# A change to a kernel

A Trainium2 kernel in Tile for eight cores. Each change is traced through the code before it is run; then its result is given, and at the end why.

## The inputs

From the reference program:

~~~python
kernel_name = 'mk_xattn_ffn_d2_seqx_r4_952b55'
~~~

The reference program's inputs, by name, type and shape, before any split over the cores:

~~~text
x: bfloat16 [8, 256, 256]
ctx_1024: bfloat16 [8, 256, 256]
L0_ffn_w_gate: bfloat16 [768, 256]
L0_ffn_w_up: bfloat16 [768, 256]
L0_ffn_w_down: bfloat16 [256, 768]
L1_xattn_Wq: bfloat16 [256, 256]
L1_xattn_bq: bfloat16 [256]
L1_xattn_Wk: bfloat16 [256, 256]
L1_xattn_bk: bfloat16 [256]
L1_xattn_Wv: bfloat16 [256, 256]
L1_xattn_bv: bfloat16 [256]
L1_xattn_Wo: bfloat16 [256, 256]
L1_xattn_bo: bfloat16 [256]
L1_ffn_W1: bfloat16 [8, 256, 512]
L1_ffn_b1: bfloat16 [8, 512]
L1_ffn_W2: bfloat16 [8, 512, 256]
L1_ffn_b2: bfloat16 [8, 256]
L1_ffn_Wr: bfloat16 [256, 8]
L1_ffn_br: bfloat16 [8]
~~~

## The kernel

This version passes the check below.

~~~python
from concourse import mybir
import numpy as np
import ml_dtypes
BF = mybir.dt.bfloat16
F = mybir.dt.float32
I16 = mybir.dt.int16
I32 = mybir.dt.int32
U16 = mybir.dt.uint16
ALU = mybir.AluOpType
AX = mybir.AxisListType
ACT = mybir.ActivationFunctionType
CORES = ("core_a", "core_b", "hbm")
QMAX = 32767.0
NEG = -1.0e30
NEGF = 0.2786
BOUND2 = 57600.0
def input_shard_spec():
    return {
        "x": (CORES, None, None),
        "ctx_1024": (CORES, None, None),
        "L0_ffn_w_gate": (CORES, None),
        "L0_ffn_w_up": (CORES, None),
        "L0_ffn_w_down": (CORES, None),
    }
def _mask():
    m = np.full((32, 32), NEG, np.float32)
    for s in range(2):
        for q in range(16):
            for k in range(q + 1):
                m[s * 16 + q, s * 16 + k] = 0.0
    return np.tile(m, (4, 8)).astype(ml_dtypes.bfloat16)
def _consts(nc):
    ident = nc.inline_tensor(np.eye(128, dtype=np.float32).astype(ml_dtypes.bfloat16), name="c_ident")
    identf = nc.inline_tensor(np.eye(128, dtype=np.float32), name="c_identf")
    mask = nc.inline_tensor(_mask(), name="c_mask")
    sel = nc.inline_tensor(np.ones((1, 128), np.float32), name="c_sel")
    blk = nc.inline_tensor(np.repeat(np.eye(4, dtype=np.float32), 32, axis=0).astype(ml_dtypes.bfloat16), name="c_blk")
    desc = nc.inline_tensor(np.tile(np.arange(8, 0, -1, dtype=np.float32), (128, 2)), name="c_desc")
    return ident, identf, mask, sel, desc, blk
def kernel(tc, ins, outs):
    nc = tc.nc
    out = outs[0]
    mm = nc.tensor.matmul
    V = nc.vector
    A = nc.scalar
    P = nc.gpsimd
    x, ctx = ins["x"], ins["ctx_1024"]
    c_ident, c_identf, c_mask, c_sel, c_desc, c_blk = _consts(nc)
    E = mybir.EngineType
    with (
        tc.manual_schedule(engines={E.PE, E.DVE, E.Activation, E.Pool, E.SP}),
        tc.sbuf_pool(name="sb", bufs=1) as sp,
        tc.sbuf_pool(name="rot", bufs=3) as rp,
        tc.psum_pool(name="ps2", bufs=2) as pp2,
        tc.psum_pool(name="ps1", bufs=4) as pp1,
    ):
        def sb(shape, dt, name):
            return sp.tile(shape, dt, name=name)
        def ps2(dt=F):
            return pp2.tile([128, 2, 512 if dt is F else 1024], dt, name="w2b", tag="w2b")
        def ps1(dt=F):
            return pp1.tile([128, 512 if dt is F else 1024], dt, name="w1b", tag="w1b")
        xt = sb([128, 2, 256], BF, "xt")
        ct = sb([128, 2, 256], BF, "ct")
        ctp = sb([128, 2, 16, 32], BF, "ctp")
        ident = sb([128, 128], BF, "ident")
        mask = sb([128, 256], BF, "mask")
        vA = sb([128, 8, 4, 32], BF, "vA")
        wraw = sb([96, 3, 256], BF, "wraw")
        identf = sb([128, 128], F, "identf")
        sel = sb([1, 128], F, "sel")
        desc = sb([128, 2, 8], F, "desc")
        blk = sb([128, 4], BF, "blk")
        wx = sb([128, 4, 2, 256], BF, "wx")
        bst = sb([1, 2, 256], BF, "bst")
        bqk = sb([1, 2, 16, 32], BF, "bqk")
        bvo = sb([1, 2, 256], BF, "bvo")
        wr = sb([128, 2, 8], BF, "wr")
        br = sb([1, 8], BF, "br")
        b1 = sb([32, 128], BF, "b1")
        b2 = sb([8, 256], BF, "b2")
        w1 = sb([128, 8, 2, 512], BF, "w1")
        w2 = sb([128, 8, 4, 256], BF, "w2")
        ones = sb([128, 512], BF, "ones")
        mhalf = sb([128, 2, 1], F, "mhalf")
        xnp = sb([128, 2, 16, 32], BF, "xnp")
        wqT = sb([128, 2, 2, 16, 32], BF, "wqT")
        V1 = sb([128, 2, 16, 17], BF, "V1")
        gst = sb([1, 7], F, "gst")
        P.memset(mhalf[:], -0.5)
        P.memset(ctp[:, :, :, 16:32], 0.0)
        P.memset(xnp[:, :, :, 16:32], 0.0)
        P.memset(wqT[:], 0.0)
        V.memset(vA[:, :, :, 16:32], 1.0)
        V.memset(ones[:], 1.0)
        V.memset(bqk[:], 0.0)
        V.memset(bqk[:, 1, :, 16:17], 1.0)
        V.memset(V1[:, :, :, 16:17], 1.0)
        V.memset(gst[:], 0.0)
        def load(eng, dst, src):
            eng.dma_start(out=dst, in_=src)
        S = nc.sync
        load(S, xt[:], x[0].rearrange("(t p) c -> p t c", p=128))
        load(A, ct[:], ctx[0].rearrange("(t p) c -> p t c", p=128))
        load(S, ident[:], c_ident[:])
        load(A, wraw[:, 0], ins["L0_ffn_w_up"][:, :])
        load(S, wraw[:, 1], ins["L0_ffn_w_gate"][:, :])
        load(S, wraw[0:96, 2], ins["L0_ffn_w_down"].rearrange("o (q c) -> q o c", q=3))
        load(S, mask[:], c_mask[:])
        for i in range(4):
            for t in range(2):
                base = 128 * t + 32 * i
                load(S, vA[:, 4 * t : 4 * t + 4, i, 0:16], ctx[0, base : base + 32, :].rearrange("(g s) (h d) -> (s h) g d", s=8, d=16))
        for n, nm in enumerate(("bq", "bk")):
            load(S, bst[:, n], ins["L1_xattn_" + nm].rearrange("(o c) -> o c", o=1))
        for n, nm in enumerate(("Wq", "Wk", "Wv", "Wo")):
            load(S, wx[:, n], ins["L1_xattn_" + nm].rearrange("(t p) c -> p t c", p=128))
        def load1(e, k):
            load(S, w1[:, e, k], ins["L1_ffn_W1"][e, 128 * k : 128 * k + 128, :])
        def load2(e, k):
            load(S, w2[:, e, 2 * k : 2 * k + 2], ins["L1_ffn_W2"][e, 256 * k : 256 * k + 256, :].rearrange("(k p) f -> p k f", p=128))
        load(S, identf[:], c_identf[:])
        load(S, sel[:], c_sel[:])
        load(S, blk[:], c_blk[:])
        for n, nm in enumerate(("bv", "bo")):
            load(S, bvo[:, n], ins["L1_xattn_" + nm].rearrange("(o c) -> o c", o=1))
        for e in range(5):
            for k in range(2):
                load1(e, k)
        def load_rest():
            load(S, b1[:], ins["L1_ffn_b1"].rearrange("e (k f) -> (e k) f", f=128))
            load(S, b2[:], ins["L1_ffn_b2"][:, :])
            load(S, desc[:].rearrange("p a b -> p (a b)"), c_desc[:])
            load(S, wr[:], ins["L1_ffn_Wr"].rearrange("(k p) e -> p k e", p=128))
            load(S, br[:], ins["L1_ffn_br"].rearrange("(o c) -> o c", o=1))
            for e in range(5, 8):
                for k in range(2):
                    load1(e, k)
        def load_w2(lo, hi):
            for e in range(lo, hi):
                for k in range(2):
                    load2(e, k)
        gu_all = sb([128, 4, 8, 96], BF, "gu_all")
        dn_all = sb([128, 6, 8, 32], BF, "dn_all")
        evs = [sb([1, 8, 2 if r == 1 else 1], F, f"ev{r}") for r in range(6)]
        every = [sb([128, 8, 256], BF, f"every{t}") for t in range(2)]
        with tc.collective(
            replica_groups=[list(range(8))],
            shared_outs=[gu_all[:], dn_all[:]] + [e[:] for e in every + evs],
            sems=10,
        ) as cc:
            def bcast(dst, src, sem, pat):
                cc.remote_dma_broadcast_einops(dst, src, remote_sem=cc.sems[sem], repeat=pat)
                cc.wait_inc(cc.sems[sem], 16, acquire=[dst])
            def warm(n, after=None):
                w = ps1()
                if after is not None:
                    mm(w[:, 0:1], lhsT=ident[:], rhs=after, start=True, stop=True)
                for _ in range(n):
                    mm(w[:, 0:256], lhsT=ident[:], rhs=ones[:, 0:256], start=True, stop=True)
            def warm2(n):
                w = ps2()
                for _ in range(n):
                    mm(w[:, 0, 0:256], lhsT=ident[:], rhs=ident[:, 0:1].to_broadcast([128, 256]), start=True, stop=True)
            def stats(src, tag):
                st = sb([128, 2, 6], F, "st" + tag)
                mv = sb([128, 2, 2], F, "mv" + tag)
                rs = sb([128, 2, 1], F, "rs" + tag)
                for t in range(2):
                    V.bn_stats(st[:, t], src[:, t])
                for t in range(2):
                    V.bn_aggr(mv[:, t], st[:, t])
                V.tensor_scalar(rs[:], mv[:, :, 1:2], 1e-5, None, ALU.add)
                P.tensor_tensor(rs[:], rs[:], mhalf[:], ALU.pow)
                return mv, rs
            def transpose_tok(src, w):
                for k in range(2):
                    for t in range(2):
                        nc.tensor.transpose(w[:, 256 * k + 128 * t : 256 * k + 128 * t + 128], src[:, t, 128 * k : 128 * k + 128], ident[:])
            def transpose_two(src, dst):
                for k in range(2):
                    w = ps1(BF)
                    for t in range(2):
                        nc.tensor.transpose(w[:, 128 * t : 128 * t + 128], src[:, t, 128 * k : 128 * k + 128], ident[:])
                    if k:
                        V.tensor_copy(dst[:, k], w[:, 0:256])
                    else:
                        A.copy(dst[:, k], w[:, 0:256])
            kT = sb([128, 16, 64], BF, "kT")
            qT = sb([128, 64, 16], BF, "qT")
            cT = sb([128, 2, 256], BF, "cT")
            for t in range(2):
                A.copy(ctp[:, t, :, 0:16], ct[:, t].rearrange("p (h d) -> p h d", d=16))
            xf = sb([128, 256], F, "xf")
            A.copy(xf[:], xt[:, 1])
            mv0, rs0 = stats(xt[:], "0")
            def k_heads(t):
                V.transpose(kT[:, :, 32 * t : 32 * t + 32], ctp[:, t])
            def norm0(t):
                V.tensor_scalar(xnp[:, t, :, 0:16], xt[:, t].rearrange("p (h d) -> p h d", d=16), mv0[:, t, 0:1], rs0[:, t], ALU.subtract, ALU.mult)
            def q_heads(t):
                V.transpose(qT[:, 32 * t : 32 * t + 32].rearrange("p s h -> p h s"), xnp[:, t])
            sps = [ps1() for _ in range(4)]
            warm2(8)
            for s in sps:
                mm(s[:, 0:256], lhsT=ident[:], rhs=mask[:], start=True, stop=False, skip_group_check=True)
            k_heads(0)
            k_heads(1)
            norm0(0)
            norm0(1)
            q_heads(0)
            q_heads(1)
            wv3 = wraw[:].rearrange("p m (b k) -> p (m b) k", k=32)
            am = sb([96, 24], F, "am")
            ws = sb([96, 24], F, "ws")
            wri = sb([96, 24], F, "wri")
            wq = sb([96, 24, 32], F, "wq")
            def w_max(m):
                V.tensor_reduce(am[:, 8 * m : 8 * m + 8], wv3[:, 8 * m : 8 * m + 8], AX.X, ALU.max, apply_absolute_value=True)
            wi = sb([96, 24, 32], I16, "wi")
            wc = sb([96, 24, 32], F, "wc")
            wd = sb([96, 24, 32], BF, "wd")
            wdv = wd[:].rearrange("p (m k b) d -> p m k (b d)", m=3, k=2)
            wT = sb([128, 3, 2, 96], BF, "wT")
            def w_by(dst, src, by, lo, hi):
                b = slice(8 * lo, 8 * hi)
                P.tensor_tensor(dst[:, b], src[:, b], by[:, b].unsqueeze(2).to_broadcast([96, 8 * (hi - lo), 32]), ALU.mult)
            def w_scale(lo, hi):
                b = slice(8 * lo, 8 * hi)
                V.tensor_scalar(ws[:, b], am[:, b], 1.0 / 7.0, 1e-12, ALU.mult, ALU.max)
                V.reciprocal(wri[:, b], ws[:, b])
            def w_round(lo, hi):
                b = slice(8 * lo, 8 * hi)
                V.tensor_scalar(wi[:, b], wq[:, b], 7.0, -8.0, ALU.min, ALU.max)
            def w_back(lo, hi):
                b = slice(8 * lo, 8 * hi)
                A.copy(wc[:, b], wi[:, b])
                w_by(wd, wc, ws, lo, hi)
            def w_turn(lo, hi, w):
                for m in range(lo, hi):
                    for k in range(2):
                        c = (2 * (m - lo) + k) * 96
                        nc.tensor.transpose(w[:, c : c + 96], wdv[:, m, k], ident[0:96, 0:96])
                A.copy(wT[:, lo:hi].rearrange("p m k i -> p (m k i)"), w[:, 0 : 192 * (hi - lo)])
            fence = sb([128, 4], BF, "fence")
            PT = sb([128, 4, 8, 32], BF, "PT")
            nmx = sb([128, 4, 8], BF, "nmx")
            pe = sb([128, 4, 8, 32], BF, "pe")
            def scores(i, t):
                s = sps[i]
                for g in range(4 * t, 4 * t + 4):
                    for j in range(4):
                        cols = slice(g * 8 + 2 * j, g * 8 + 2 * j + 2)
                        mm(
                            s[32 * j : 32 * j + 32, 32 * g : 32 * g + 32],
                            lhsT=qT[32 * i : 32 * i + 16, cols, :].rearrange("p s h -> p (s h)"),
                            rhs=kT[32 * i : 32 * i + 16, :, cols].rearrange("p h s -> p s h"),
                            start=False, stop=False, tile_position=(32 * i, 32 * j), skip_group_check=True,
                        )
            def row_max(i):
                s = sps[i]
                V.tensor_reduce(nmx[:, i], s[:, 0:256].rearrange("p (g k) -> p g k", k=32), AX.X, ALU.max, negate=True)
            def soft(i):
                s = sps[i]
                mm(
                    s[:, 0:256].rearrange("p (g k) -> p g k", k=32), lhsT=ident[:],
                    rhs=nmx[:, i].unsqueeze(2).to_broadcast([128, 8, 32]), start=False, stop=True, skip_group_check=True,
                )
                A.activation(pe[:, i].rearrange("p g k -> p (g k)"), s[:, 0:256], ACT.Exp, scale=0.25)
            def ptrans(i):
                V.transpose(PT[:, i].rearrange("p g k -> p (g k)"), pe[:, i].rearrange("p g k -> p (g k)"))
            def av(i):
                for g in range(8):
                    for j in range(4):
                        mm(
                            ops[j // 2][32 * i : 32 * i + 32, j % 2, 32 * g : 32 * g + 32],
                            lhsT=vA[32 * j : 32 * j + 32, g, i, :],
                            rhs=PT[32 * j : 32 * j + 32, i, g, :],
                            start=True, stop=True, tile_position=(32 * j, 32 * i),
                        )
            for t in range(2):
                for i in range(4):
                    scores(i, t)
            w_max(0)
            for i in range(4):
                row_max(i)
            for i in range(4):
                soft(i)
            ops = [ps2(), ps2()]
            for i in range(4):
                ptrans(i)
                av(i)
            w_max(1)
            oT = sb([128, 16, 8, 4, 2], BF, "oT")
            for j in range(4):
                src = ops[j // 2][:, j % 2, 0:256].rearrange("p (g s q) -> p g s q", g=8, s=2)
                dst = oT[:, :, :, j, :].rearrange("p q g s -> p g s q")
                if j // 2:
                    A.copy(dst, src)
                else:
                    V.tensor_copy(dst, src)
            P.tensor_copy(bqk[:, :, :, 0:16], bst[:].rearrange("p n (h d) -> p n h d", d=16))
            w_scale(0, 2)
            w_by(wq, wv3, wri, 0, 2)
            x1 = sb([128, 2, 256], F, "x1")
            rden = sb([128, 16, 2], F, "rden")
            at = sb([128, 16, 2, 32], BF, "at")
            x1v = x1[:].rearrange("p t (q d) -> p q t d", q=16)
            for b in range(2):
                qs = slice(8 * b, 8 * b + 8)
                V.transpose(at[:, qs].rearrange("p q t d -> p (q t d)"), oT[:, qs].rearrange("p q g j s -> p (q g j s)"))
            w_round(0, 2)
            A.copy(wc[:, 0:16], wi[:, 0:16])
            w_by(wd, wc, ws, 0, 1)
            w = ps1(BF)
            transpose_tok(ct, w)
            A.copy(cT[:].rearrange("p k s -> p (k s)"), w[:, 0:512])
            V.reciprocal(rden[:], at[:, :, :, 16])
            for b in range(2):
                qs = slice(8 * b, 8 * b + 8)
                V.tensor_tensor(x1v[:, qs], at[:, qs, :, 0:16], rden[:, qs].unsqueeze(3).to_broadcast([128, 8, 2, 16]), ALU.mult)
            V.tensor_tensor(x1[:, 0], x1[:, 0], xt[:, 0], ALU.add)
            P.tensor_tensor(x1[:, 1], x1[:, 1], xf[:], ALU.add)
            w_by(wd, wc, ws, 1, 2)
            w_turn(0, 2, ps1(BF))
            bcast(gu_all[:], wT[:, 0:2].rearrange("p m k i -> p (m k) i"), 0, "R p k i -> S p k R i")
            wvoT = sb([128, 2, 2, 256], BF, "wvoT")
            b1T = sb([128, 32], F, "b1T")
            KT = sb([128, 4, 256], BF, "KT")
            bcol = sb([128, 2, 4], F, "bcol")
            bvT = sb([128, 2], BF, "bvT")
            bob = sb([128, 256], F, "bob")
            k2m = sb([1, 1], F, "k2m")
            def prep_w(n, alone=1):
                w = ps1(BF) if alone else ps2(BF)[:, 0]
                transpose_tok(wx[:, n], w)
                if n < 2:
                    A.copy(wqT[:, n, :, :, 0:16], w[:, 0:512].rearrange("p (k h d) -> p k h d", k=2, d=16))
                else:
                    A.copy(wvoT[:, n - 2], w[:, 0:512].rearrange("p (k c) -> p k c", k=2))
            def prep_bias():
                w = ps1()
                for n in range(2):
                    for hg in range(4):
                        mm(w[:, 4 * n + hg : 4 * n + hg + 1], lhsT=bqk[:, n, 4 * hg : 4 * hg + 4].rearrange("p h d -> p (h d)"), rhs=ones[0:1, 0:1], start=True, stop=True)
                for k in range(2):
                    mm(w[:, 8 + k : 9 + k], lhsT=bvo[0:1, 0, 128 * k : 128 * k + 128], rhs=ones[0:1, 0:1], start=True, stop=True)
                A.copy(bcol[:].rearrange("p n g -> p (n g)"), w[:, 0:8])
                A.copy(bvT[:], w[:, 8:10])
            def proj(dst_ps, n, src, hg):
                o = dst_ps[:, 256 * (hg % 2) : 256 * (hg % 2) + 256]
                for k in range(2):
                    mm(o, lhsT=wqT[:, n, k, 4 * hg : 4 * hg + 4].rearrange("p h d -> p (h d)"), rhs=src[:, k], start=(k == 0), stop=(k == 1))
                return o
            def prep_kv():
                for hp in range(2):
                    w = ps1()
                    o = [proj(w, 1, cT, hg) for hg in (2 * hp, 2 * hp + 1)]
                    for b in range(2):
                        hg = 2 * hp + b
                        A.activation(KT[:, hg], o[b], ACT.Identity, bias=bcol[:, 1, hg : hg + 1])
            def prep_v():
                w = ps1()
                for t in range(2):
                    for k in range(2):
                        mm(w[:, 256 * t : 256 * t + 256], lhsT=cT[:, k, 128 * t : 128 * t + 128], rhs=wvoT[:, 0, k], start=(k == 0), stop=(k == 1))
                A.copy(V1[:, :, :, 0:16], w[:].rearrange("p (t h d) -> p t h d", t=2, d=16))
            def prep_o():
                w = ps2(BF)
                nc.tensor.transpose(w[:, 0, 0:32], b1[:], ident[0:32, 0:32])
                A.copy(b1T[:], w[:, 0, 0:32])
                w = ps2()[:, 0]
                mm(w[:, 0:256], lhsT=ones[0:1, 0:128], rhs=bvo[:, 1], start=True, stop=False)
                for k in range(2):
                    mm(w[:, 0:256], lhsT=bvT[:, k : k + 1].to_broadcast([128, 128]), rhs=wvoT[:, 1, k], start=False, stop=(k == 1))
                A.copy(bob[:], w[:, 0:256])
            sqs = sb([128, 4, 256], BF, "sqs")
            ncol = sb([128, 2], F, "ncol")
            def square(src):
                V.tensor_tensor(sqs[:], src[:], src[:], ALU.mult)
            def norm_mm(n):
                w = ps1()
                norm_mms(w)
                norm_col(w, n)
            def norm_mms(w):
                for hg in range(4):
                    for t in range(2):
                        mm(w[:, 8 * hg + 4 * t : 8 * hg + 4 * t + 4], lhsT=sqs[:, hg, 128 * t : 128 * t + 128], rhs=blk[:], start=True, stop=True)
            def norm_col(w, n):
                V.tensor_reduce(ncol[:, n : n + 1], w[:, 0:32], AX.X, ALU.max)
            def norm_max(n, dst):
                w = ps1()
                nc.tensor.transpose(w[0:1, 0:128], ncol[:, n : n + 1], identf[:])
                V.tensor_reduce(dst[:], w[0:1, 0:128], AX.X, ALU.max)
            prep_bias()
            prep_w(1)
            prep_w(0)
            prep_w(2)
            prep_kv()
            def local_max(loc, n, r):
                tp = ps2()[:, 0]
                for f in range(n):
                    nc.tensor.transpose(tp[0:1, 128 * f : 128 * f + 128], loc[:, f : f + 1], identf[:])
                V.tensor_reduce(gslot(r), tp[0:1, 0 : 128 * n].rearrange("p (f q) -> p f q", f=n), AX.X, ALU.max)
            def gslot(r):
                lo = r + (r > 1)
                return gst[:, lo : lo + 1 + (r == 1)]
            def share_max(r):
                bcast(evs[r][:], gslot(r), 2 + r, "R p f -> S p R f")
            def send_max(loc, n, r):
                local_max(loc, n, r)
                share_max(r)
            def spread(n, r):
                gp = ps2()
                mm(gp[:, 0, 0 : 8 * n], lhsT=sel[:], rhs=evs[r][:].rearrange("p r f -> p (r f)"), start=True, stop=True)
                return gp[:, 0]
            def unit(gp, n, floor, u, inv):
                V.tensor_scalar(junk[:, 0:n], gp[:, 0:n], 1.0 / QMAX, floor, ALU.mult, ALU.max, accum_out=u)
                V.reciprocal(inv, u)
            junk = sb([128, 16], F, "junk")
            def scal(name):
                return sb([128, 1], F, name)[:]
            def floor_over(s, tag):
                f = sb([128, 1], F, "fl" + tag)
                V.reciprocal(f[:], s)
                V.tensor_scalar(f[:], f[:], 1e-12, None, ALU.mult)
                return f[:]
            mv1, rs1 = stats(x1[:], "1")
            yc = sb([128, 2, 256], F, "yc")
            for t in range(2):
                V.tensor_scalar(yc[:, t], x1[:, t], mv1[:, t, 0:1], None, ALU.subtract)
            am1 = sb([128, 2], F, "am1")
            V.tensor_reduce(am1[:], yc[:], AX.X, ALU.max, apply_absolute_value=True)
            lm = sb([128, 1], F, "lm0")
            lj = sb([128, 2], F, "lj0")
            V.tensor_tensor_reduce(lj[:], am1[:], rs1[:].rearrange("p t o -> p (t o)"), 1.0, 0.0, ALU.mult, ALU.max, accum_out=lm[:])
            send_max(lm, 1, 0)
            xn1 = sb([128, 2, 256], F, "xn1")
            for t in range(2):
                V.tensor_scalar(xn1[:, t], yc[:, t], rs1[:, t], None, ALU.mult)
            prep_v()
            xp = [ps1(), ps1()]
            for t in range(2):
                for k in range(2):
                    nc.tensor.transpose(xp[k][:, 128 * t : 128 * t + 128], xn1[:, t, 128 * k : 128 * k + 128], identf[:])
            square(KT)
            w_max(2)
            w_scale(2, 3)
            w_by(wq, wv3, wri, 2, 3)
            s1, i1 = scal("s1"), scal("i1")
            unit(spread(1, 0), 8, 1e-12, s1, i1)
            warm(8)
            xi = sb([128, 2, 256], I16, "xi")
            xq = sb([128, 2, 256], BF, "xq")
            V.tensor_scalar(xi[:, 0], xp[0][:, 0:256], i1, None, ALU.mult)
            A.activation(xi[:, 1], xp[1][:, 0:256], ACT.Copy, scale=i1)
            for k in range(2):
                V.tensor_copy(xq[:, k], xi[:, k])
            S.dma_start(out=fence[0:1, 0:4], in_=xq[0:1, 0, 0:4])
            load_rest()
            w_round(2, 3)
            w_back(2, 3)
            fl2 = floor_over(s1, "2")
            guv = gu_all[:].rearrange("p (m k) r i -> p m k (r i)", m=2)
            p01 = [[ps1(), ps1()] for _ in range(2)]
            p2 = ps2()
            def piece(m, p):
                return p01[p][m][:] if p < 2 else p2[:, m]
            for m in (1, 0):
                for p in range(3):
                    for c in (2 * p, 2 * p + 1):
                        for k in range(2):
                            mm(piece(m, p)[:, 256 * (c % 2) : 256 * (c % 2) + 256], lhsT=guv[:, m, k, 128 * c : 128 * c + 128], rhs=xq[:, k], start=(k == 0), stop=(k == 1))
            w_turn(2, 3, ps2(BF)[:, 0])
            lgp = sb([128, 2, 3], F, "lgp")
            lg = sb([128, 2], F, "lg")
            for p in range(3):
                V.tensor_reduce(lgp[:, 0, p : p + 1], piece(1, p), AX.X, ALU.min, negate=True)
                V.tensor_reduce(lgp[:, 1, p : p + 1], piece(1, p), AX.X, ALU.max)
            V.tensor_reduce(lg[:], lgp[:], AX.X, ALU.max)
            send_max(lg, 2, 1)
            bcast(dn_all[:], wT[:, 2].rearrange("p k (q o) -> p (k q) o", q=3), 1, "R p k i -> S p k R i")
            lup = sb([128, 3], F, "lup")
            lu = sb([128, 1], F, "lu")
            nu = sb([128, 3, 512], I16, "nu")
            ng = sb([128, 2, 512], I16, "ng")
            th = sb([128, 3, 512], F, "th")
            nsg = sb([128, 2, 512], U16, "nsg")
            nf = sb([128, 3, 512], I16, "nf")
            ff = sb([128, 3, 512], F, "ff")
            gt = sb([128, 1], BF, "gt")
            fi = sb([128, 512], I32, "fi")
            ng2 = sb([128, 512], I32, "ng2")
            nsg2 = sb([128, 512], I32, "nsg2")
            w2i = sb([128, 512], I16, "w2i")
            ngs = [ng[:, 0], ng[:, 1], ng2[:]]
            nsgs = [nsg[:, 0], nsg[:, 1], nsg2[:]]
            nmax = sb([128, 1], I16, "nmax")
            nsgm = sb([128, 1], U16, "nsgm")
            flag3 = sb([1, 1], I32, "flag3")
            l4 = sb([128, 3], F, "l4")
            l4m = sb([128, 1], F, "l4m")
            ug, ig, hsg, gpos, thm, fm, r3, fl3, u3, i3, uu, iu = (
                scal(n_) for n_ in ("ug", "ig", "hsg", "gpos", "thm", "fm", "r3", "fl3", "u3", "i3", "uu", "iu")
            )
            for p in range(3):
                V.tensor_reduce(lup[:, p : p + 1], piece(0, p), AX.X, ALU.max, apply_absolute_value=True)
            gp = spread(2, 1)
            V.tensor_scalar(junk[:, 0:16], gp[:, 0:16], 1.0 / QMAX, fl2, ALU.mult, ALU.max, accum_out=ug)
            V.tensor_scalar(junk[:, 0:8], gp[:, 1:16:2], 1.0, -3.0e38, ALU.mult, ALU.max, accum_out=gpos)
            V.reciprocal(ig, ug)
            V.tensor_reduce(lu[:], lup[:], AX.X, ALU.max)
            V.tensor_scalar(hsg, ug, s1, 0.5, ALU.mult, ALU.mult)
            V.tensor_scalar(nmax[:], gpos, ig, None, ALU.mult)
            send_max(lu, 1, 2)
            A.activation(ng[:, 0], piece(1, 0), ACT.Copy, scale=ig)
            A.activation(thm, nmax[:], ACT.Tanh, scale=hsg)
            for p, nxt in ((0, 2), (2, 1), (1, None)):
                A.activation(th[:, p], ngs[p], ACT.Tanh, scale=hsg)
                if nxt:
                    A.activation(ngs[nxt], piece(1, nxt), ACT.Copy, scale=ig)
            P.tensor_scalar(w2i[:], th[:, 2], 32768.0, 1.0, ALU.mult, ALU.mult)
            P.tensor_scalar(nsg2[:], w2i[:], 32768.0, 1.0, ALU.add, ALU.mult)
            P.tensor_scalar(nsg[:, 1], th[:, 1], 32768.0, 32768.0, ALU.mult, ALU.add)
            P.tensor_tensor(fi[:], ng2[:], nsg2[:], ALU.mult)
            V.tensor_scalar(r3, ug, s1, 1.0 / 65536.0, ALU.mult, ALU.mult)
            V.reciprocal(fl3, r3)
            V.tensor_scalar(fl3, fl3, 1e-12, None, ALU.mult)
            V.tensor_scalar(nsgm[:], thm, 32768.0, 32768.0, ALU.mult, ALU.add)
            V.tensor_tensor(fm, nmax[:], nsgm[:], ALU.mult)
            V.tensor_scalar(nsg[:, 0], th[:, 0], 32768.0, 32768.0, ALU.mult, ALU.add)
            V.tensor_scalar(u3, fm, 1.0 / QMAX, fl3, ALU.mult, ALU.max)
            V.tensor_scalar(flag3[:], fm[0:1], r3[0:1], NEGF, ALU.mult, ALU.is_lt)
            V.reciprocal(i3, u3)
            def product(p, alone=True):
                if alone:
                    V.scalar_tensor_tensor(nf[:, p], ngs[p], i3, nsgs[p], ALU.mult, ALU.mult)
                V.tensor_tensor(ff[:, p], nf[:, p], nu[:, p], ALU.mult)
            def biggest(p):
                V.tensor_reduce(l4[:, p : p + 1], ff[:, p], AX.X, ALU.max, apply_absolute_value=True)
            V.scalar_tensor_tensor(nf[:, 0], ng[:, 0], i3, nsg[:, 0], ALU.mult, ALU.mult)
            unit(spread(1, 2), 8, fl2, uu, iu)
            l3 = sb([128, 1], F, "l3")
            V.memset(l3[:], 0.0)
            fv3 = nc.values_load(flag3[0:1, 0:1], engines=[E.PE, E.DVE])
            with tc.If(fv3 != 0, preferred_fallthrough_block=False):
                for p in range(3):
                    V.tensor_tensor(ff[:, p], ngs[p], nsgs[p], ALU.mult)
                V.tensor_reduce(l3[:], ff[:].rearrange("p a b -> p (a b)"), AX.X, ALU.max, apply_absolute_value=True)
                local_max(l3, 1, 4)
            prep_w(3, 0)
            V.tensor_scalar(nu[:, 0], piece(0, 0), iu, None, ALU.mult)
            for p in (1, 2):
                A.activation(nu[:, p], piece(0, p), ACT.Copy, scale=iu)
            A.activation(nf[:, 2], fi[:], ACT.Copy, scale=i3)
            S.dma_start(out=fence[0:1, 0:2], in_=nu[0:1, 0, 0:2].bitcast(BF))
            load_w2(0, 4)
            warm(14)
            product(0, False)
            V.scalar_tensor_tensor(nf[:, 1], ng[:, 1], i3, nsg[:, 1], ALU.mult, ALU.mult)
            biggest(0)
            product(1, False)
            V.memset(gt[:], 0.0)
            warm(10, gt[:])
            biggest(1)
            product(2, False)
            biggest(2)
            V.tensor_reduce(l4m[:], l4[:], AX.X, ALU.max)
            send_max(l4m, 1, 3)
            r4, fl4 = scal("r4"), None
            def units4():
                V.tensor_scalar(r4, u3, r3, s1, ALU.mult, ALU.mult)
                V.tensor_scalar(r4, r4, uu, None, ALU.mult)
            units4()
            share_max(4)
            with tc.If(fv3 != 0, preferred_fallthrough_block=False):
                unit(spread(1, 4), 8, fl3, u3, i3)
                for p in range(3):
                    product(p)
                    biggest(p)
                V.tensor_reduce(l4m[:], l4[:], AX.X, ALU.max)
                units4()
                local_max(l4m, 1, 5)
            share_max(5)
            with tc.If(fv3 != 0, preferred_fallthrough_block=False):
                V.tensor_copy(evs[3][:], evs[5][:])
            fl4 = floor_over(r4, "4")
            u4, i4, s4 = scal("u4"), scal("i4"), scal("s4")
            warm(7)
            unit(spread(1, 3), 8, fl4, u4, i4)
            warm(8)
            no = sb([128, 3, 512], I16, "no")
            nob = sb([128, 6, 256], BF, "nob")
            V.tensor_scalar(no[:, 0], ff[:, 0], i4, None, ALU.mult)
            A.activation(no[:, 1], ff[:, 1], ACT.Copy, scale=i4)
            P.tensor_scalar(no[:, 2], ff[:, 2], i4, 1.0, ALU.mult, ALU.mult)
            for p in range(3):
                V.tensor_copy(nob[:, 2 * p : 2 * p + 2], no[:, p].rearrange("p (c s) -> p c s", c=2))
            S.dma_start(out=fence[0:1, 0:4], in_=nob[0:1, 5, 0:4])
            load_w2(4, 8)
            V.tensor_scalar(s4, u4, r4, None, ALU.mult)
            dp = [ps1(), ps1()]
            for p in range(3):
                for t in range(2):
                    for c in (2 * p, 2 * p + 1):
                        kk = (c % 2) * 3 + c // 2
                        mm(dp[t][:, 0:256], lhsT=nob[:, c, 128 * t : 128 * t + 128], rhs=dn_all[:, kk].rearrange("p r o -> p (r o)"), start=(c == 0), stop=(c == 5))
            x2 = sb([128, 2, 256], F, "x2")
            for t in range(2):
                V.scalar_tensor_tensor(x2[:, t], dp[t][:, 0:256], s4, x1[:, t], ALU.mult, ALU.add)
            kn = ps1()
            norm_mms(kn)
            prep_o()
            warm(14)
            xn2 = sb([128, 2, 256], BF, "xn2")
            mv2, rs2 = stats(x2[:], "2")
            x2b = sb([128, 2, 256], F, "x2b")
            for t in range(2):
                V.tensor_tensor(x2b[:, t], x2[:, t], bob[:], ALU.add)
            for t in range(2):
                V.tensor_scalar(xn2[:, t], x2[:, t], mv2[:, t, 0:1], rs2[:, t], ALU.subtract, ALU.mult)
            xT2 = sb([128, 2, 256], BF, "xT2")
            transpose_two(xn2, xT2)
            Qa = sb([128, 4, 256], BF, "Qa")
            def queries(hg):
                o = proj(ps1(), 0, xT2, hg)
                V.tensor_scalar(Qa[:, hg], o, bcol[:, 0, hg : hg + 1], None, ALU.add)
            queries(0)
            queries(1)
            On = sb([128, 2, 256], BF, "On")
            rcd = sb([128, 2, 16], F, "rcd")
            q2m = sb([1, 1], F, "q2m")
            flag = sb([1, 1], I32, "flag")
            nh = (12, 4)
            ndv = [ps1()[:, 0 : 34 * n_].rearrange("p (t h d) -> p t h d", t=2, d=17) for n_ in nh]
            pxs = [sb([128, 2, 2, 256], BF, f"pexp{n}") for n in range(8)]
            def st(n):
                hg, hp = n // 2, n % 2
                s = ps2()
                for kt in range(2):
                    for h4 in (2 * hp, 2 * hp + 1):
                        mm(
                            s[:, h4 % 2, 256 * kt : 256 * kt + 256],
                            lhsT=KT[32 * h4 : 32 * h4 + 32, hg, 128 * kt : 128 * kt + 128],
                            rhs=Qa[32 * h4 : 32 * h4 + 32, hg, :],
                            start=True, stop=True, tile_position=(32 * h4, 0),
                        )
                px = pxs[n]
                A.activation(px[:].rearrange("p b k q -> p b (k q)"), s[:], ACT.Exp, scale=0.25)
            def pv(n):
                px = pxs[n]
                for b in range(2):
                    for qt in range(2):
                        for kt in range(2):
                            mm(
                                ndv[n // 6][:, qt, (2 * n + b) % 12], lhsT=px[:, b, kt, 128 * qt : 128 * qt + 128],
                                rhs=V1[:, kt, 2 * n + b], start=(kt == 0), stop=(kt == 1),
                            )
            def normalize(part):
                h0, n = 12 * part, nh[part]
                V.reciprocal(rcd[:, :, h0 : h0 + n], ndv[part][:, :, :, 16])
                V.tensor_tensor(
                    On[:, :, 16 * h0 : 16 * (h0 + n)].rearrange("p t (h d) -> p t h d", d=16), ndv[part][:, :, :, 0:16],
                    rcd[:, :, h0 : h0 + n].unsqueeze(3).to_broadcast([128, 2, n, 16]), ALU.mult,
                )
            OT = sb([128, 2, 256], BF, "OT")
            def heads_out(k, copy):
                w = ps1(BF)
                for t in range(2):
                    nc.tensor.transpose(w[:, 128 * t : 128 * t + 128], On[:, t, 128 * k : 128 * k + 128], ident[:])
                copy(OT[:, k], w[:, 0:256])
            def run(lo, hi):
                st(lo)
                for n in range(lo, hi):
                    if n + 1 < hi:
                        st(n + 1)
                    pv(n)
            ngm = sb([128, 4, 2, 4, 32], BF, "ngm")
            P.memset(ngm[:], 0.0)
            def true_max():
                for hg in range(4):
                    for hp in range(2):
                        s = ps2()
                        for h4 in (2 * hp, 2 * hp + 1):
                            for qt in range(2):
                                mm(
                                    s[:, h4 % 2, 256 * qt : 256 * qt + 256],
                                    lhsT=Qa[32 * h4 : 32 * h4 + 16, hg, 128 * qt : 128 * qt + 128],
                                    rhs=KT[32 * h4 : 32 * h4 + 16, hg, :],
                                    start=True, stop=True, tile_position=(32 * h4, 0),
                                )
                        V.tensor_reduce(
                            ngm[:, hg, :, 2 * hp : 2 * hp + 2, 16].rearrange("p q h -> p h q"),
                            s[:].rearrange("p b (q k) -> p b q k", q=2), AX.X, ALU.max, negate=True,
                        )
                    mp = ps1()
                    for qt in range(2):
                        mm(mp[:, 128 * qt : 128 * qt + 128], lhsT=ngm[:, hg, qt].rearrange("p h d -> p (h d)"), rhs=ident[:], start=True, stop=True)
                    V.tensor_tensor(Qa[:, hg], mp[:, 0:256], Qa[:, hg], ALU.add)
            st(0)
            st(1)
            queries(2)
            queries(3)
            norm_col(kn, 0)
            square(Qa)
            norm_max(0, k2m)
            st(2)
            pv(0)
            norm_mm(1)
            st(3)
            pv(1)
            norm_max(1, q2m)
            V.tensor_scalar(flag[:], q2m[:], k2m[:], BOUND2, ALU.mult, ALU.is_gt)
            st(4)
            pv(2)
            st(5)
            pv(3)
            st(6)
            pv(4)
            st(7)
            fv = nc.values_load(flag[0:1, 0:1], engines=[E.PE, E.DVE, E.Activation])
            pv(5)
            with tc.If(fv != 0, preferred_fallthrough_block=False):
                true_max()
                run(0, 6)
                st(6)
                st(7)
            normalize(0)
            pv(6)
            pv(7)
            heads_out(0, A.copy)
            normalize(1)
            heads_out(1, V.tensor_copy)
            x3 = sb([128, 2, 256], F, "x3")
            op = [ps1(), ps1()]
            for k in range(2):
                for t in range(2):
                    mm(op[t][:, 0:256], lhsT=OT[:, k, 128 * t : 128 * t + 128], rhs=wvoT[:, 1, k], start=(k == 0), stop=(k == 1))
            for t in range(2):
                V.tensor_tensor(x3[:, t], op[t][:, 0:256], x2b[:, t], ALU.add)
            warm(14)
            xn3 = sb([128, 2, 256], BF, "xn3")
            mv3, rs3 = stats(x3[:], "3")
            for t in range(2):
                V.tensor_scalar(xn3[:, t], x3[:, t], mv3[:, t, 0:1], rs3[:, t], ALU.subtract, ALU.mult)
            xT3 = sb([128, 2, 256], BF, "xT3")
            transpose_two(xn3, xT3)
            hTs = [sb([128, 4, 256], BF, f"hT{e}") for e in range(8)]
            oh = sb([128, 2, 8], F, "oh")
            acc = sb([128, 2, 256], F, "acc")
            mine = sb([128, 2, 256], BF, "mine")
            ohb = sb([128, 2, 8], BF, "ohb")
            ohT = sb([8, 256], BF, "ohT")
            def router():
                rlp = ps1()
                rl = rlp[:, 0:16].rearrange("p (t e) -> p t e", t=2)
                for t in range(2):
                    mm(rl[:, t], lhsT=ones[0:1, 0:128], rhs=br[:], start=True, stop=False)
                    for k in range(2):
                        mm(rl[:, t], lhsT=xT3[:, k, 128 * t : 128 * t + 128], rhs=wr[:, k], start=False, stop=(k == 1))
                return rl
            def pick(rl):
                lmx = sb([128, 2, 1], F, "lmx")
                V.tensor_reduce(lmx[:], rl, AX.X, ALU.max)
                key = sb([128, 2, 8], F, "key")
                V.tensor_tensor(key[:], rl, lmx[:].to_broadcast([128, 2, 8]), ALU.is_equal)
                V.tensor_tensor(key[:], key[:], desc[:], ALU.mult)
                V.tensor_reduce(lmx[:], key[:], AX.X, ALU.max)
                V.tensor_tensor(oh[:], key[:], lmx[:].to_broadcast([128, 2, 8]), ALU.is_equal)
                V.tensor_copy(ohb[:], oh[:])
            def bias2():
                w = ps2(BF)[:, 0]
                for t in range(2):
                    nc.tensor.transpose(w[0:8, 128 * t : 128 * t + 128], ohb[:, t], ident[:])
                V.tensor_copy(ohT[:], w[0:8, 0:256])
            def bias2b():
                yb = ps2()[:, 0]
                for t in range(2):
                    mm(yb[:, 256 * t : 256 * t + 256], lhsT=ohT[:, 128 * t : 128 * t + 128], rhs=b2[:], start=True, stop=True)
                V.tensor_tensor(x3[:].rearrange("p t c -> p (t c)"), yb, x3[:].rearrange("p t c -> p (t c)"), ALU.add)
            def up(e, nv):
                hz = [ps1(), ps1()]
                for f in range(4):
                    for k in range(2):
                        mm(hz[f // 2][:, 256 * (f % 2) : 256 * (f % 2) + 256], lhsT=w1[:, e, k, 128 * f : 128 * f + 128], rhs=xT3[:, k], start=(k == 0), stop=(k == 1))
                for f in range(4):
                    hv = hz[f // 2][:, 256 * (f % 2) : 256 * (f % 2) + 256]
                    bias = b1T[:, 4 * e + f : 4 * e + f + 1]
                    if f < 2 or not nv:
                        A.activation(hTs[e][:, f], hv, ACT.Relu, bias=bias)
                    else:
                        V.tensor_scalar(hTs[e][:, f], hv, bias, 0.0, ALU.add, ALU.max)
            def down(e, t):
                y = ps1()[:] if t else ps2()[:, 0]
                for f in range(4):
                    mm(y[:, 0:256], lhsT=hTs[e][:, f, 128 * t : 128 * t + 128], rhs=w2[:, e, f], start=(f == 0), stop=(f == 3))
                V.scalar_tensor_tensor((mine if e == 7 else acc)[:, t], y[:, 0:256], oh[:, t, e : e + 1], (x3 if e == 0 else acc)[:, t], ALU.mult, ALU.add)
            def emit(t):
                bcast(every[t][:], mine[:, t], 8 + t, "R p f -> S p R f")
                nc.sync.dma_start(out=out[:, 128 * t : 128 * t + 128, :].rearrange("r p c -> p r c"), in_=every[t][:])
            up(0, 0)
            rl = router()
            pick(rl)
            up(1, 1)
            up(2, 0)
            bias2()
            up(3, 1)
            bias2b()
            for e in range(4, 8):
                down(e - 4, 0)
                up(e, (e + 1) % 2)
            for e in range(4, 8):
                down(e, 0)
            emit(0)
            for e in range(8):
                down(e, 1)
            emit(1)
~~~

## The check

Each version is built for the chip and then run in the instruction-level simulator with its race detector on. The run must end, and the outputs must be finite and agree with the reference within bounds. A version can fail by a data race, a semaphore race, a deadlock, NaN or inf, wrong values, a read of memory that it has not written, or a refusal by the build. The simulator fills memory that was never written with NaN and refuses most reads of bytes that still belong to an earlier tile. Tile gives a tile its slot at its first write; tiles of one tag take their slots in the order in which the code first writes them, while other ready work may be reordered; a deadlock over slots is found when the kernel is built.

## Change 1, to the kernel above

~~~diff
--- before.py
+++ after.py
@@ -257,6 +257,13 @@
                             rhs=kT[32 * i : 32 * i + 16, :, cols].rearrange("p h s -> p s h"),
                             start=False, stop=False, tile_position=(32 * i, 32 * j), skip_group_check=True,
                         )
+            tree = sb([96, 16, 31], F, "tree")
+            lo = 0
+            for n in (16, 8, 4, 2, 1):
+                src = wv3[:, 0:16] if n == 16 else tree[:, :, lo - 2 * n : lo]
+                dst = am[:, 0:16].unsqueeze(2) if n == 1 else tree[:, :, lo : lo + n]
+                P.tensor_tensor(dst, src[:, :, 0:n], src[:, :, n : 2 * n], ALU.abs_max)
+                lo += n
             def row_max(i):
                 s = sps[i]
                 V.tensor_reduce(nmx[:, i], s[:, 0:256].rearrange("p (g k) -> p g k", k=32), AX.X, ALU.max, negate=True)
@@ -281,7 +288,6 @@
             for t in range(2):
                 for i in range(4):
                     scores(i, t)
-            w_max(0)
             for i in range(4):
                 row_max(i)
             for i in range(4):
@@ -290,7 +296,10 @@
             for i in range(4):
                 ptrans(i)
                 av(i)
-            w_max(1)
+                if i == 1:
+                    w_scale(0, 2)
+                    w_by(wq, wv3, wri, 0, 2)
+            w_round(0, 2)
             oT = sb([128, 16, 8, 4, 2], BF, "oT")
             for j in range(4):
                 src = ops[j // 2][:, j % 2, 0:256].rearrange("p (g s q) -> p g s q", g=8, s=2)
@@ -300,8 +309,7 @@
                 else:
                     V.tensor_copy(dst, src)
             P.tensor_copy(bqk[:, :, :, 0:16], bst[:].rearrange("p n (h d) -> p n h d", d=16))
-            w_scale(0, 2)
-            w_by(wq, wv3, wri, 0, 2)
+            w_back(0, 2)
             x1 = sb([128, 2, 256], F, "x1")
             rden = sb([128, 16, 2], F, "rden")
             at = sb([128, 16, 2, 32], BF, "at")
@@ -309,21 +317,17 @@
             for b in range(2):
                 qs = slice(8 * b, 8 * b + 8)
                 V.transpose(at[:, qs].rearrange("p q t d -> p (q t d)"), oT[:, qs].rearrange("p q g j s -> p (q g j s)"))
-            w_round(0, 2)
-            A.copy(wc[:, 0:16], wi[:, 0:16])
-            w_by(wd, wc, ws, 0, 1)
             w = ps1(BF)
             transpose_tok(ct, w)
             A.copy(cT[:].rearrange("p k s -> p (k s)"), w[:, 0:512])
+            w_turn(0, 2, ps1(BF))
+            bcast(gu_all[:], wT[:, 0:2].rearrange("p m k i -> p (m k) i"), 0, "R p k i -> S p k R i")
             V.reciprocal(rden[:], at[:, :, :, 16])
             for b in range(2):
                 qs = slice(8 * b, 8 * b + 8)
                 V.tensor_tensor(x1v[:, qs], at[:, qs, :, 0:16], rden[:, qs].unsqueeze(3).to_broadcast([128, 8, 2, 16]), ALU.mult)
             V.tensor_tensor(x1[:, 0], x1[:, 0], xt[:, 0], ALU.add)
             P.tensor_tensor(x1[:, 1], x1[:, 1], xf[:], ALU.add)
-            w_by(wd, wc, ws, 1, 2)
-            w_turn(0, 2, ps1(BF))
-            bcast(gu_all[:], wT[:, 0:2].rearrange("p m k i -> p (m k) i"), 0, "R p k i -> S p k R i")
             wvoT = sb([128, 2, 2, 256], BF, "wvoT")
             b1T = sb([128, 32], F, "b1T")
             KT = sb([128, 4, 256], BF, "KT")
~~~

### Trace

1. Hunks in order.
 - Hunk 1 adds the SBUF tile `tree` [96,16,31] F and five Pool `tensor_tensor` instructions with `ALU.abs_max`. They read `wv3[:, 0:16]` and write `tree` and `am[:, 0:16]`.
 - Hunk 2 drops `w_max(0)` from Vector.
 - Hunk 3 drops `w_max(1)`, puts `w_scale(0, 2)` and `w_by(wq, wv3, wri, 0, 2)` after `av(1)`, and puts `w_round(0, 2)` after the loop. It touches `ws`, `wri`, `wq`, `wi`.
 - Hunk 4 replaces the old scale/by pair with `w_back(0, 2)`, touching `wc` and `wd`.
 - Hunk 5 drops the old round, copy and two `w_by` calls. `w_turn(0, 2, ps1(BF))` and the broadcast of `gu_all` move ahead of the reciprocal of `rden`. The tag is `w1b`; collective semaphore 0 moves in position only.

2. Tree indices, by hand.
 - n=16: `src = wv3[:, 0:16]` is [96,16,32]. The halves are 0:16 and 16:32, and the destination is `tree[:, :, 0:16]`; lo becomes 16.
 - n=8: the source is `tree[:, :, 0:16]`, halves 0:8 and 8:16, destination 16:24; lo=24.
 - n=4: source 16:24, destination 24:28; lo=28.
 - n=2: source 24:28, destination 28:30; lo=30.
 - n=1: source 28:30, halves of width 1. The destination is `am[:, 0:16].unsqueeze(2)`, [96,16,1].
 Every source column was written by the trip before. Column 30 is neither written nor read. No trip reads and writes the same columns.

3. Does the tree give the same number as the removed reduction? `w_max(m)` reduced with `ALU.max` and `apply_absolute_value=True` over 32 values of each block. Taking `abs_max` as the larger of the two absolute values, pairs (k, k+16) are folded first, then eight, four, two and one, so all 32 enter exactly once. The inputs are bf16 and the intermediates fp32, so maxima are exact. `am` comes out non-negative and equal.

4. Coverage of `am`. `w_scale(0, 2)` reads `am[:, 0:16]`, and the tree writes exactly those. Columns 16:24 still come from `w_max(2)`, which stays before `w_scale(2, 3)`. `wv3` is `p (m b) k` with b=8, so 0:16 is m=0 and m=1, both loaded by the two `wraw[:, 0]` and `wraw[:, 1]` DMAs before the tree in the code.

5. Is the new Pool operand legal? All operands are SBUF, start at partition 0 and span 96 partitions; no PSUM is involved, so the ban on GpSimd touching PSUM is not met. The free patterns are at most two dimensions. Mixed bf16 input with fp32 output already occurs on Pool in `w_by`'s first call, which reads `wv3` and writes `wq`. Whether Pool takes `abs_max` in this instruction is not settled by any printed line: the kernel shows `ALU.pow`, `ALU.mult` and `ALU.add` there. The Trainium skill does not say. This stays an open build risk.

6. Pool to Pool ordering. The Trainium skill's GPSIMD page warns that consecutive Pool instructions do not order the eight cores where one reads partitions another core wrote. Each trip reads the same 0 to 95 partitions that it writes, so each core consumes its own 16. Tile also tracks the read-after-write over `tree`. Nothing is left open here.

7. Python names. `lo`, `n`, `src` and `dst` are now assigned at kernel level. `w_by`, `w_scale`, `w_round`, `w_back`, `w_turn` take `lo` as a parameter; `gslot` assigns its own; `load`, `bcast`, `stats` have parameters named likewise. `row_max` and `soft` do not use them. No helper picks up the stale value 31.

8. Engine order, looking for a cycle.
 - Pool: the `rs0` pow, the tree (waits on two DMAs), `xnp`-unrelated work none, then `w_by(wq)` (waits on `wri` from Vector), the `bqk` copy, `w_by(wd)`, the `gu_all` broadcast (waits on ScalarE's `wT` copy), then x1.
 - Vector: `row_max` four times, `ptrans(0)`, `ptrans(1)`, `w_scale` (needs the tree), `ptrans(2)`, `ptrans(3)`, `w_round` (needs `wq` from Pool), then `oT` copies.
 - Pool's `wq` product needs only `wri`, which Vector issued before `ptrans(2)`. Pool's earlier pow needs Vector's `stats`, earlier still.
 - ScalarE: four `Exp`, the two `oT` copies, then `wc` from `wi` (Vector, earlier), the `cT` copy, the `wT` copy.
 - PE: `av`, ct transposes, then the `wd` transposes, which need Pool's `wd`, which needs ScalarE's `wc`.
 Every arrow points backwards in code order, so no loop closes.

9. Does w_back cover what was removed? Before: `A.copy(wc[:, 0:16], wi[:, 0:16])`, then `w_by` for 0..1 and 1..2. Now `w_back(0, 2)` gives b = 0:16 for both the copy and the product with `ws`. The bytes match, and `ws[:, 0:16]` is written by the moved `w_scale`. `w_round` reads `wq[:, 0:16]`, written in the i == 1 trip. The second-phase writes to columns 16:24 are disjoint.

10. PSUM slots. Tag `w1b` has 4: the `sps` tiles hold all four, then come the ct transposes and `w_turn`'s tile, in that same sequence as before. The ct tile takes a slot after an `sps` tile's last reader, its `Exp`, issued long before. `w_turn`'s tile takes another `sps` slot likewise. Its 2·2·96 = 384 bf16 columns fit 1024. Tag `w2b` is untouched: `warm2`, then the two `ops`.

11. The broadcast. It reads `wT[:, 0:2]`, written by `w_turn`'s copy on the preceding line. `gu_all` has no earlier reader, and its first reader is `guv` after `unit(spread(1, 0))`. Semaphore 0 is used once, waited to 16. Every core reaches the send from local data only, so even an immediate wait ends.

12. Space. The growth is 16·31·4 = 1984 bytes per partition. Summing the `sb` tiles, rounded to 32 bytes:
 - through `gst`: 59680;
 - collective tiles (6144+3072+224+8192): 77312;
 - through `fence`: 94656;
 - through `at`: 105088;
 - through `xq`: 119456;
 - the FFN tiles through `l3`: 149504;
 - `no`, `nob`, x2 group: 161792;
 - through `ngm`, with `pxs` 16384: 184512;
 - through `hTs` 16384: 204992;
 - the rest: 208768.
 With `tree` the sum is 210752. The SBUF page gives about 208 KiB usable, 212992 bytes. About 2240 bytes remain. The `rot` pool has no tile in the printed code. It fits, though narrowly if the builder keeps further reserves.

13. Weighing. Arithmetic, coverage, slots and ordering all close. The riskiest new access is the last tree trip writing `am[:, 0:16].unsqueeze(2)`, later read by Vector; it is closed by `w_scale`'s read of the same tile and columns, which Tile orders. What remains is a refusal by the build, either over `abs_max` on Pool or over space. The forecast is a pass.

Verdict before the run: it passes the check (chance of passing: 73 in 100).

### Result

The version was refused by the build.

~~~text
AssertionError: tensor_tensor on nc.gpsimd: abs_max with in0 dt.bfloat16, in1 dt.bfloat16 and out dt.float32 has no Pool-engine datapath: with a floating-point out the Pool engine runs only pow, or add, subtract and mult on floating-point inputs (neuron-cc: NCC_IBIR766 "the Pool engine only supports pow/add/subtract/mult for float TensorTensor", or NCC_IXCG966 / NCC_IXCG083 when in0 is a 32- or 64-bit integer); use nc.vector.tensor_tensor
~~~

## Trying a fix

Step 5 left this open: the tree's first trip is the refused `P.tensor_tensor`, `abs_max` with two bf16 halves of `wv3` and fp32 `tree`. The later all-fp32 trips break the same rule, so the one looped line moves to Vector, as the message advises.

~~~diff
--- before.py
+++ after.py
@@ -263,5 +263,5 @@
                 src = wv3[:, 0:16] if n == 16 else tree[:, :, lo - 2 * n : lo]
                 dst = am[:, 0:16].unsqueeze(2) if n == 1 else tree[:, :, lo : lo + n]
-                P.tensor_tensor(dst, src[:, :, 0:n], src[:, :, n : 2 * n], ALU.abs_max)
+                V.tensor_tensor(dst, src[:, :, 0:n], src[:, :, n : 2 * n], ALU.abs_max)
                 lo += n
             def row_max(i):
~~~

All five trips leave Pool, whose remaining new work is the multiplication already used in `w_by`. On Vector both inputs start at partition 0, and the trips wait only for the two `wraw` loads, so no cycle forms before `row_max`. Space stays at 210752 of about 212,800 bytes by the trace's sum. The remaining risks are Vector's handling of `abs_max`, a narrower space limit and a fault hidden by the refusal; a pass is likely. Chance of passing: 86 in 100.

The patched version stopped with an error in the simulator.

~~~text
concourse.bass_interp.WorkerFailure: Worker process crashed during simulation: 1 (exit code 1), 2 (exit code 1), 3 (exit code 1), 4 (exit code 1), 5 (exit code 1), 6 (exit code 1), 7 (exit code 1), 8 (exit code 1)
Worker 1 raised NotImplementedError: DVE TensorTensor wait:S[DMAHW2_88]>=16 out=[dt.float32@tree_245_set:[[496, 96], [31, 16], [1, 16]]] in=[dt.bfloat16@wraw_114_set:[[768, 96], [32, 16], [1, 16]], dt.bfloat16@wraw_114_set+16:[[768, 96], [32, 16], [1, 16]]] op=AluOpType.abs_max  update:S[DVE_88]++1 layer=timed_kernel: abs_max has no VectorE implementation on trn2 (neuron-cc rejects it); use GpSimd
(The other workers' errors are in this exception's `raised`, and on stderr.)
~~~

### A second try, on top of the first

The first patch cured the Pool refusal and the build went through, but its cause was too narrow: the engine was swapped while the operation stayed. Worker 1 now stops at the first trip, out `tree` [96, 16, 16], inputs `wraw` at offsets 0 and 16, because `abs_max` has no VectorE implementation on trn2. The message's "use GpSimd" is closed too: the first message leaves Pool only pow, add, subtract and mult for this float case, so a plain max tree with a floating-point out cannot run there either. The repair must fill `am[:, 0:16]` before the moved `w_scale(0, 2)`. The kernel's `w_max` does so with `ALU.max` and `apply_absolute_value=True`, so its calls for m=0 and m=1 take the tree's place. The moved scaling, rounding, transposes and broadcast stay.

~~~diff
--- before.py
+++ after.py
@@ -258,11 +258,6 @@
                             start=False, stop=False, tile_position=(32 * i, 32 * j), skip_group_check=True,
                         )
-            tree = sb([96, 16, 31], F, "tree")
-            lo = 0
-            for n in (16, 8, 4, 2, 1):
-                src = wv3[:, 0:16] if n == 16 else tree[:, :, lo - 2 * n : lo]
-                dst = am[:, 0:16].unsqueeze(2) if n == 1 else tree[:, :, lo : lo + n]
-                V.tensor_tensor(dst, src[:, :, 0:n], src[:, :, n : 2 * n], ALU.abs_max)
-                lo += n
+            for m in range(2):
+                w_max(m)
             def row_max(i):
                 s = sps[i]
~~~

Both reductions are the form that the passing kernel ran, and together they write the 16 columns that `w_scale(0, 2)` reads. They wait only for the `wraw` loads and precede `row_max` on Vector, so no cycle forms. Removing `tree` frees 1984 bytes per partition. The earlier `w_back` and broadcast have not yet run to the end, so a fault there could still show, but their operands and slots were traced as ordered. A pass is very likely. Chance of passing: 94 in 100.

The patched version passed the check.

The pass shows that the early `w_max` calls work with the moved scaling, rounding, turn and broadcast, in the simulator only and not on a chip. The patch cures the fault for the check: `abs_max` is gone. It gives up the tree and its place on Pool, so Vector does both reductions again, now ahead of `row_max`. The moved parts were not tested one by one.

## Why change 1 failed

The deciding rule comes from the first message: what Pool can run depends on the ALU operation together with the dtypes, and a float maximum of magnitudes is not in its list. The second run adds a rule of its own: Vector's `tensor_tensor` has no `abs_max` on trn2 either, so the tree as written fits neither engine.

Before the change, the reduction was a `tensor_reduce` on Vector with `ALU.max`, which takes the absolute value through `apply_absolute_value=True` and needs no such operation.

On a chip. The build refuses this version, so no program exists and nothing reaches a chip.

The trace in hindsight. Step 5 reached the place and left it open: "Whether Pool takes `abs_max` in this instruction is not settled by any printed line". Step 13 called the last tree trip "the riskiest new access", which was wrong: the first trip was the one refused. It named the open point among what remained and still forecast a pass. The rule itself is not printed before the run. A warning was: every floating-point `P.tensor_tensor` in the passing kernel uses `ALU.pow`, `ALU.mult` or `ALU.add`, and both maxima that the change removes ran on Vector. The mixed-dtype `w_by` call showed only that mult is accepted.

Step 3 assumed the meaning of `abs_max`; no run executed it on either engine.

Step 12's total of 210752 recounts correctly, but six subtotals do not: they are 94272 through `fence`, 104704 through `at`, 118624 through `xq`, 149088 through `l3`, 161664 through `xT2` and 184384 through `ngm`. Space, the second risk named, was no fault: the first try still held `tree` and got through the build. The patched version has no `tree`.

To carry over. When a reduction is rewritten as a chain of `tensor_tensor`, check the ALU operation together with the input and output dtypes against what the chosen engine runs. With a floating-point out, the message allows Pool only pow, or add, subtract and mult on floating-point inputs. Moving the chain to another engine needs the same check again: Vector has no `abs_max` on trn2.
